# A change to a kernel

A Trainium2 kernel in raw Bass. Each change is traced through the code before it is run; then its result is given, and at the end why.

## The inputs

From the reference program:

~~~python
kernel_name = 'mk_conv_preact_d2_conv_nhwc256_r2_291665'
_drawn_inputs = setup_inputs
def setup_inputs(seed: int=0):
    np.random.seed(seed)
    _w = jnp.asarray
    def _rec_inputs():
        import jax
        import jax.numpy as jnp
        _gk = jax.random.key(seed)
        x = 7.22e-05 + 1 * jax.random.normal(jax.random.fold_in(_gk, 1), (32, 32, 32, 128), jnp.float32)
        return x
    x = _rec_inputs()
    def _L0_conv_setup():
        import jax, jax.numpy as jnp
        import numpy as np
        B, V, H, CIN, S = (32, 32, 32, 128, 128)
        key = jax.random.key(seed)
        k1, k2 = jax.random.split(key)
        x = jax.random.normal(k1, (B, V, H, CIN), dtype=jnp.float32)
        accumulators = jax.random.uniform(k2, (V, H, CIN, S), dtype=jnp.float32, minval=0.1, maxval=1.1)
        return {'x': x, 'accumulators': accumulators}
    _L0_conv_all = _L0_conv_setup()
    _L0_conv_in = {k: v for k, v in _L0_conv_all.items() if k in ('accumulators',)}
    del _L0_conv_all
    def _L1_conv_setup():
        import jax, jax.numpy as jnp
        import numpy as np
        NEG_SLOPE = 0.01
        LN_EPS = 1e-05
        L2_EPS = 1e-12
        key = jax.random.key(seed)
        ks = jax.random.split(key, 8)
        B, T, N, C = (16, 32, 32, 128)
        local_feat = jax.random.normal(ks[0], (B, T, N, C), dtype=jnp.float32)
        global_feat = jax.random.normal(ks[1], (B, C), dtype=jnp.float32)
        pos = jax.random.normal(ks[2], (B, T * N, 3), dtype=jnp.float32)
        adj_w = jax.random.normal(ks[3], (C, C), dtype=jnp.float32) * (1.0 / np.sqrt(C))
        affine_w = jax.random.normal(ks[4], (C, C), dtype=jnp.float32) * np.sqrt(2.0 / C)
        affine_b = jnp.zeros((C,), dtype=jnp.float32)
        ln_g = jnp.ones((C,), dtype=jnp.float32)
        ln_b = jnp.zeros((C,), dtype=jnp.float32)
        return {'local_feat': local_feat, 'global_feat': global_feat, 'pos': pos, 'adj_w': adj_w, 'affine_w': affine_w, 'affine_b': affine_b, 'ln_g': ln_g, 'ln_b': ln_b}
    _L1_conv_all = _L1_conv_setup()
    _L1_conv_in = {k: v for k, v in _L1_conv_all.items() if k in ('global_feat', 'pos', 'adj_w', 'affine_w', 'affine_b', 'ln_g', 'ln_b')}
    del _L1_conv_all
    return {'x': x, 'L0_conv_accumulators': _L0_conv_in['accumulators'], 'L1_conv_global_feat': _L1_conv_in['global_feat'], 'L1_conv_pos': _L1_conv_in['pos'], 'L1_conv_adj_w': _L1_conv_in['adj_w'], 'L1_conv_affine_w': _L1_conv_in['affine_w'], 'L1_conv_affine_b': _L1_conv_in['affine_b'], 'L1_conv_ln_g': _L1_conv_in['ln_g'], 'L1_conv_ln_b': _L1_conv_in['ln_b']}
def setup_inputs(seed=0):
    import zlib
    import numpy as np
    out = dict(_drawn_inputs(seed))
    spreads = {'L1_conv_affine_b': (0.0, 0.1), 'L1_conv_ln_g': (1.0, 0.2), 'L1_conv_ln_b': (0.0, 0.1)}
    factors = {}
    for name, (base, spread) in spreads.items():
        noise = np.random.default_rng([zlib.crc32(name.encode()), seed]).standard_normal(out[name].shape)
        drawn = base * np.exp(spread * noise) if base else spread * noise
        out[name] = jnp.asarray(drawn.astype(out[name].dtype))
    for name, factor in factors.items():
        out[name] = (out[name] * factor).astype(out[name].dtype)
    return out
~~~

## The kernel

This version passes the check below. Parts that the changes do not touch are left out, as marked.

~~~python
from contextlib import ExitStack
import concourse.bass as bass
import numpy as np
from concourse import mybir
F32 = mybir.dt.float32
F32R = mybir.dt.float32r
I32 = mybir.dt.int32
ALU = mybir.AluOpType
ACT = mybir.ActivationFunctionType
AX = mybir.AxisListType
P = 128
B = 32
NPOS = 1024
C = 128
G = 32
GC = C // G
GN_EPS, LN_EPS, NORM_MIN, SLOPE, SHARP = 1e-5, 1e-5, 1e-12, 0.01, 5.0
LIMIT = 24.0
Q = 4
CJ = 4
CP = Q * CJ
NCH = NPOS // CP
GP = 128
GCH = GP // CP
NGR = NPOS // GP
WS = 4
LOADS = 16
IPL = B // LOADS
PIECES = (2, 4)
NS = 12
TT = NPOS // P
HW = NPOS // 2
HT = TT // 2
UN = 2 * TT
RING = 4
LAG = 4
PAIRS = 3
AWAY = 5
BACK = 9
CAST = (3, 7, 11, 14)
QR = NPOS // Q
QH = HW // Q
def casts_before(g):
    return (g // UN) * len(CAST) + sum(k < g % UN for k in CAST)
def build(nc, x, acc, adj_w, aff_w, aff_b, ln_g, ln_b, out, norm_rows, factor_rows):
    ctx = ExitStack()
    with ctx:
        def sem(name):
            return ctx.enter_context(nc.semaphore(name))
        def sb(name, shape, dt=F32, c=ctx):
            return c.enter_context(nc.sbuf_tensor(name, shape, dt))
        X = sb("X", [P, B, NPOS])
# ... lines 53 to 59 left out
        Wlo = sb("Wlo", [P, C], F32R)
        lbc = sb("lbc", [P, 1])
        lb01 = sb("lb01", [P, 1])
        RS = sb("RS", [P, B])
        NB = sb("NB", [P, B])
        flag = sb("flag", [1, 1], I32)
        l0 = ExitStack()
        Wt = sb("Wt", [P, WS, CP, C], c=l0)
        LL = sb("LL", [P, 2, 2, CJ * C], c=l0)
        st = sb("st", [P, B, PIECES[1], 6], c=l0)
        same_group = sb("same_group", [P, P], c=l0)
        tmp = ExitStack()
        H = sb("H", [P, P], c=tmp)
        adj_sb = sb("adj_sb", [P, C], c=tmp)
        aff_sb = sb("aff_sb", [P, C], c=tmp)
# ... lines 75 to 78 left out
        col = sb("col", [P, 1], c=tmp)
        mask = sb("mask", [P, 1], c=tmp)
        dev = sb("dev", [P, B, PIECES[1], 2], c=tmp)
        gsum = sb("gsum", [P, B], c=tmp)
        gvar = sb("gvar", [P, B], c=tmp)
        mean = sb("mean", [P, B], c=tmp)
        vv = sb("vv", [P, B], c=tmp)
        lv = sb("lv", [P, B], c=tmp)
        yr = sb("yr", [P, B], c=tmp)
        ar = sb("ar", [P, B], c=tmp)
        tmp.close()
        ET = sb("ET", [P, 2, B, GP], c=l0)
        l0.close()
        l1 = ExitStack()
        ZB = sb("ZB", [P, NPOS], c=l1)
        SQ = sb("SQ", [P, NPOS], c=l1)
        nTh = sb("nTh", [P, 2, NPOS], F32R, l1)
        nTl = sb("nTl", [P, 2, NPOS], F32R, l1)
# ... lines 97 to 99 left out
        hl = sb("hl", [P, 4, HT, C], F32R, l1)
        Ph = sb("Ph", [P, RING, HW], F32R, l1)
        Pl = sb("Pl", [P, RING, HW], F32R, l1)
        OpF = sb("OpF", [P, 2, HW], c=l1)
        n2x = sb("n2x", [P, QR], c=l1)
        n2y = sb("n2y", [P, QR], c=l1)
        n2a = sb("n2a", [P, QR], c=l1)
# ... lines 107 to 111 left out
        room = [X[:, B - AWAY + i, :] for i in range(AWAY)]
        ZT = [ZB[:, :], room[0]]
# ... lines 114 to 117 left out
        GT = OpF[:, :, :].rearrange("p t c -> p (t c)")
        PS = ctx.enter_context(nc.psum_tensor("PS", [P, 8, 512], F32))
        TR = [PS[:, i, :] for i in (4, 5)]
        MISC = PS[:, 6, :]
        SETUP = PS[:, 7, :]
        SL = [PS[:, i, :] for i in range(RING)]
        OO = [PS[:, i, :] for i in (4, 5)]
        W0, W1 = PS[:, 6, :], PS[:, 7, :]
# ... lines 126 to 131 left out
        flag_ready = sem("flag_ready")
        image_loaded = [sem(f"image_loaded{i}") for i in range(LOADS)]
        weights_loaded = [sem(f"weights_loaded{i}") for i in range(WS)]
        stat_pieces = sem("stat_pieces")
        stat_steps = sem("stat_steps")
        stat_sums = sem("stat_sums")
        stat_roots = sem("stat_roots")
        exps_ready = sem("exps_ready")
# ... lines 140 to 143 left out
        x_added = sem("x_added")
        spilled = [sem(f"spilled{i}") for i in range(AWAY)]
# ... lines 146 to 148 left out
        z_ready = sem("z_ready")
# ... lines 150 to 154 left out
        rn_loaded = sem("rn_loaded")
        nT_ready = sem("nT_ready")
        nTh_ready = sem("nTh_ready")
        nTl_ready = sem("nTl_ready")
# ... lines 159 to 185 left out
        NCONST = 12
# ... lines 187 to 193 left out
        def place(b):
            return b if b < B - AWAY else b - (B - AWAY)
        def out_of(n):
            return pairs[n % PAIRS][:, 0, :]
        def fac_of(n):
            return pairs[n % PAIRS][:, 1, :]
        def broadcast(row):
            return row.unsqueeze(1).broadcast_to([1, P, row.shape[-1]])
        GD_TILE, GA_TILE, GP_TILE = 3, 1, 3
        GD_PREP, GA_PREP, GP_PREP = 18, 3, 5
        GD_FIN, GA_FIN, GP_FIN = 9, 2, 2
        GD = GD_PREP + TT * GD_TILE + 2 * GD_FIN
        GA = GA_PREP + TT * GA_TILE + 2 * GA_FIN
        GPE = GP_PREP + TT * GP_TILE + 2 * GP_FIN
        GM = 16 * (Q + 2 * (Q + 1))
        @block.sync
        def _(sp):
# ... lines 211 to 241 left out
            def bring_back(i):
                sp.dma_start(X[:, i, :], out[B - AWAY + i, :, :]).then_inc(returned, 16)
            def attention():
                sp.wait_ge(stat_steps, 2 * NS)
                for i in range(AWAY):
                    spill(i)
                for b in range(-2, B + 2):
# ... lines 249 to 284 left out
        def _(pool):
# ... lines 286 to 333 left out
            def add_residual(b, e):
                n = 2 * b + e
                pool.wait_ge(leaky_done, n + 1)
                xv = X[:, place(b), half(e)]
                pool.tensor_tensor(xv, xv, out_of(n), ALU.add).then_inc(residual_added, 1)
            def attention():
                for b in range(-1, B + 2):
                    if b >= 2:
                        add_residual(b - 2, 0)
                    if b + 1 < B:
# ... lines 344 to 355 left out
            with pool.If(bounded == 1):
                attention()
            with pool.Else():
                pool.wait_ge(stat_steps, 2 * NS)
        @block.scalar
        def _(act):
            act.preload_act_table_set("natural_log_exp_and_others")
            act.wait_ge(setup_products, 3)
            act.activation(squares[:, :], SETUP[:, 2 * C:3 * C], ACT.Square, accum_out=col[:, :]).then_inc(gram_squared, 1)
            def roots(turn):
                act.wait_ge(stat_steps, NS * turn + 8)
                act.activation(lv[:, :], vv[:, :], ACT.Ln).then_inc(stat_roots, 1)
                act.wait_ge(stat_roots, 2 * turn + 1)
                act.activation(yr[:, :], lv[:, :], ACT.Exp, scale=-0.5).then_inc(stat_roots, 1)
            def exps(g, images):
                for b in images:
                    act.activation(ET[:, g % 2, b, :], X[:, b, g * GP:(g + 1) * GP], ACT.Exp,
                                   bias=NB[:, b:b + 1], scale=RS[:, b:b + 1]).then_inc(exps_ready, 1)
            def logs(c):
                act.wait_ge(products_ready, c + 1)
                if c >= 2:
                    act.wait_ge(transposed, c - 1)
                u = c % 2
                act.activation(LL[:, u, :, :], PS[:, 2 * u:2 * u + 2, :], ACT.Ln).then_inc(logs_ready, 1)
            roots(0)
            act.wait_ge(stat_steps, NS)
            exps(0, range(B))
            per = B // GCH
            for c in range(NCH):
                g, i = divmod(c, GCH)
                if g + 1 < NGR:
                    if i == 0 and g:
                        act.wait_ge(products_ready, GCH * g)
                    exps(g + 1, range(i * per, (i + 1) * per))
                logs(c)
            roots(1)
            def token_squares(b):
                if b < 2:
                    act.wait_ge(stat_steps, 2 * NS)
                    if b:
                        act.wait_ge(spilled[0], 16)
                else:
                    act.wait_ge(nT_ready, b - 1)
                    act.wait_ge(values_made, 2 * (b - 1))
                if b == B - AWAY:
                    act.wait_ge(returned, 16 * AWAY)
                act.activation(ZT[b % 2], X[:, place(b), :], ACT.Square, bias=NB[:, b:b + 1], scale=RS[:, b:b + 1])\
                    .then_inc(sq_ready, 1)
            def norm_roots(b):
                act.wait_ge(n2_clamped, b + 1)
                act.activation(n2a[:, :], n2x[:, :], ACT.Ln).then_inc(n2_roots, 1)
                act.wait_ge(n2_roots, 2 * b + 1)
                if b:
                    act.wait_ge(n2_kept, 16 * b)
                act.activation(n2y[:, :], n2a[:, :], ACT.Exp, scale=-0.5).then_inc(n2_roots, 1)
            def tokens_upper(b):
                act.wait_ge(nT_ready, b + 1)
                act.activation(nTh[:, b % 2, :], SQ[:, :], ACT.Copy).then_inc(nTh_ready, 1)
            def queries_upper(b, e):
                act.wait_ge(queries_made, 2 * b + e + 1)
                if b and e == 0:
                    act.wait_ge(logits_ready, UN * (b - 1) + TT)
                act.activation(uTh[:, uslot(b, e), :], W0, ACT.Copy).then_inc(uTh_ready, 1)
            def values_upper(b, e):
                act.wait_ge(hf_ready, 2 * b + e + 1)
                if b >= 2:
                    act.wait_ge(attended, UN * (b - 2) + TT + HT * (e + 1))
                act.activation(hh[:, hslot(b, e), :, :].rearrange("p t c -> p (t c)"), hf[:, e, :], ACT.Copy)\
                    .then_inc(hh_ready, 1)
            def weights(b, k):
                g = UN * b + k
                sl = SL[g % RING]
                act.wait_ge(logits_ready, g + 1)
                if k not in CAST:
                    if g >= RING:
                        act.wait_ge(attended, g - RING + 1)
                    act.activation(Ph[:, g % RING, :], sl, ACT.Exp, scale=SHARP)
                act.activation(sl, sl, ACT.Exp, scale=SHARP).then_inc(weights_ready, 1)
            def take_output(b, e):
                n = 2 * b + e
                act.wait_ge(attended, UN * b + (e + 1) * TT)
                if n >= PAIRS:
                    act.wait_ge(residual_added, n - PAIRS + 1)
                elif n:
                    act.wait_ge(spilled[n], 16)
                act.activation(out_of(n), OO[e], ACT.Copy).then_inc(output_taken, 1)
                act.activation(fac_of(n), OO[e], ACT.Square).then_inc(output_taken, 1)
            def deviation_roots(b, e):
                n = 2 * b + e
# ... lines 445 to 454 left out
            def shift_rows(b, e):
                n = 2 * b + e
                act.wait_ge(y_made, n + 1)
                act.activation(out_of(n), (W1, W0)[e], ACT.Identity, bias=lb01[:, :], scale=SLOPE).then_inc(y_shifted, 1)
            def attention():
                for b in range(-2, B + 2):
                    for k in range(UN):
                        if 0 <= b < B:
                            weights(b, k)
                        if k == 0 and b >= 2:
                            shift_rows(b - 2, 1)
                        if k == 1 and 0 <= b + 1 < B:
                            values_upper(b + 1, 0)
                        if k == 3:
                            if 1 <= b <= B:
                                take_output(b - 1, 1)
                                deviation_roots(b - 1, 0)
                            if 0 <= b + 1 < B:
                                tokens_upper(b + 1)
                        if k == 4:
                            if 0 <= b + 1 < B:
                                values_upper(b + 1, 1)
                            if b + 2 < B:
                                token_squares(b + 2)
                        if k == 7 and b + 2 < B:
                            norm_roots(b + 2)
                        if k == 7 and 1 <= b <= B:
                            deviation_roots(b - 1, 1)
                        if k == 9 and 0 <= b + 1 < B:
                            queries_upper(b + 1, 0)
                        if k == 12 and 0 <= b + 1 < B:
                            queries_upper(b + 1, 1)
                        if k == 12 and 0 <= b < B:
                            take_output(b, 0)
                        if k == 13 and 1 <= b <= B:
                            shift_rows(b - 1, 0)
            def general():
                act.wait_ge(stat_steps, 2 * NS)
                with act.Fori(0, B) as b:
                    d, p, a = b * GD, b * GPE, b * GA
                    act.wait_ge(g_dve, d + 1)
# ... lines 496 to 517 left out
        def _(dve):
# ... lines 519 to 537 left out
            def piece(turn, m, b):
                w = NPOS // PIECES[turn]
                return dve.bn_stats(st[:, b, m, :], X[:, b, m * w:(m + 1) * w])
            def statistics(turn):
                pieces = PIECES[turn]
                parts = st[:, :, 0:pieces, :].rearrange("p b m (e s) -> p b m e s", s=3)
                d = dev[:, :, 0:pieces, :]
                at = NS * turn
                dve.wait_ge(stat_pieces, 1 + turn)
                dve.tensor_reduce(gsum[:, :], parts[:, :, :, :, 1], AX.XY, ALU.add).then_inc(stat_steps, 1)
                dve.wait_ge(stat_sums, 2 * turn + 1)
                dve.tensor_scalar(mean[:, :], MISC[:, 0:B], 1.0 / (2 * pieces * GC), None, ALU.mult)\
                    .then_inc(stat_steps, 1)
                dve.wait_ge(stat_steps, at + 2)
                dve.tensor_tensor(d, parts[:, :, :, :, 1],
                                  mean[:, :].unsqueeze(2).unsqueeze(3).broadcast_to([P, B, pieces, 2]),
                                  ALU.subtract).then_inc(stat_steps, 1)
                dve.wait_ge(stat_steps, at + 3)
                dve.tensor_tensor(d, d, d, ALU.mult).then_inc(stat_steps, 1)
                dve.wait_ge(stat_steps, at + 4)
                dve.tensor_reduce(gvar[:, :], d, AX.XY, ALU.add).then_inc(stat_steps, 1)
                dve.tensor_reduce(gsum[:, :], parts[:, :, :, :, 2], AX.XY, ALU.add).then_inc(stat_steps, 1)
                dve.wait_ge(stat_steps, at + 6)
                dve.scalar_tensor_tensor(out=gsum[:, :], in0=gvar[:, :], scalar=float(NPOS // (2 * pieces)),
                                         in1=gsum[:, :], op0=ALU.mult, op1=ALU.add).then_inc(stat_steps, 1)
                dve.wait_ge(stat_sums, 2 * turn + 2)
                dve.tensor_scalar(vv[:, :], MISC[:, B:2 * B], 1.0 / (NPOS * GC), GN_EPS, ALU.mult, ALU.add)\
                    .then_inc(stat_steps, 1)
                dve.wait_ge(stat_roots, 2 * turn + 2)
                dve.scalar_tensor_tensor(out=ar[:, :], in0=vv[:, :], scalar=-0.5, in1=yr[:, :], op0=ALU.mult,
                                         op1=ALU.mult).then_inc(stat_steps, 1)
                dve.wait_ge(stat_steps, at + 9)
                dve.tensor_tensor(ar[:, :], ar[:, :], yr[:, :], ALU.mult).then_inc(stat_steps, 1)
                dve.wait_ge(stat_steps, at + 10)
                dve.scalar_tensor_tensor(out=RS[:, :], in0=ar[:, :], scalar=1.5, in1=yr[:, :], op0=ALU.add,
                                         op1=ALU.mult).then_inc(stat_steps, 1)
                dve.wait_ge(stat_steps, at + 11)
                dve.scalar_tensor_tensor(out=NB[:, :], in0=mean[:, :], scalar=-1.0, in1=RS[:, :], op0=ALU.mult,
                                         op1=ALU.mult).then_inc(stat_steps, 1)
            for i in range(LOADS):
                dve.wait_ge(image_loaded[i], 16)
                for b in range(i * IPL, (i + 1) * IPL):
                    for m in range(PIECES[0]):
                        done = piece(0, m, b)
            done.then_inc(stat_pieces, 1)
            statistics(0)
            per = NCH // PIECES[1]
            ipc = B // per
            for c in range(NCH):
# ... lines 587 to 591 left out
                if m:
                    if i == 0:
                        dve.wait_ge(x_added, per * m)
                    for b in range(i * ipc, (i + 1) * ipc):
                        piece(1, m - 1, b)
            dve.wait_ge(x_added, NCH)
            for b in range(B):
                done = piece(1, PIECES[1] - 1, b)
            done.then_inc(stat_pieces, 1)
            statistics(1)
            def tokens(b):
                dve.wait_ge(n2_made, b + 1)
                dve.tensor_scalar(ZT[b % 2], X[:, place(b), :], RS[:, b:b + 1], NB[:, b:b + 1], ALU.mult, ALU.add)\
                    .then_inc(z_ready, 1)
            def clamp(b):
                dve.wait_ge(n2_made, b + 1)
                dve.tensor_scalar(n2x[:, :], W0[:, 0:QR], NORM_MIN**2, None, ALU.max).then_inc(n2_clamped, 1)
            def inverse_norms(b):
                dve.wait_ge(n2_roots, 2 * b + 2)
                dve.scalar_tensor_tensor(out=n2a[:, :], in0=n2x[:, :], scalar=-0.5, in1=n2y[:, :], op0=ALU.mult,
                                         op1=ALU.mult).then_inc(n2_steps, 1)
                dve.wait_ge(n2_steps, 3 * b + 1)
                dve.tensor_tensor(n2a[:, :], n2a[:, :], n2y[:, :], ALU.mult).then_inc(n2_steps, 1)
                dve.wait_ge(n2_steps, 3 * b + 2)
                dve.scalar_tensor_tensor(out=n2y[:, :], in0=n2a[:, :], scalar=1.5, in1=n2y[:, :], op0=ALU.add,
                                         op1=ALU.mult).then_inc(n2_steps, 1)
            def queries_lower(b, e):
                dve.wait_ge(uTh_ready, 2 * b + e + 1)
                dve.tensor_tensor(uTl[:, uslot(b, e), :], W0, uTh[:, uslot(b, e), :].bitcast(F32), ALU.subtract)\
                    .then_inc(uTl_ready, 1)
            def values_full(b, e):
                dve.wait_ge(values_made, 2 * b + e + 1)
                if b:
                    dve.wait_ge(hl_ready, 2 * (b - 1) + e + 1)
                elif e == 0:
                    dve.wait_ge(spilled[3], 16)
                dve.tensor_tensor(hf[:, e, :].rearrange("p (t c) -> p t c", c=C), W1.rearrange("p (t c) -> p t c", c=C),
                                  b1[:, :].unsqueeze(1).broadcast_to([P, HT, C]), ALU.add).then_inc(hf_ready, 1)
# ... lines 630 to 651 left out
            def leaky(b, e):
                n = 2 * b + e
                dve.wait_ge(y_shifted, n + 1)
                dve.scalar_tensor_tensor(out=out_of(n), in0=(W1, W0)[e], scalar=lbc[:, :], in1=out_of(n), op0=ALU.add,
                                         op1=ALU.max).then_inc(leaky_done, 1)
            def attention():
                for b in range(-2, B + 2):
                    for k in range(UN):
                        if 0 <= b < B:
                            weights(b, k)
                        if k == 0 and 0 <= b + 1 < B:
                            values_full(b + 1, 0)
                        if k == 0 and b >= 2:
                            leaky(b - 2, 1)
                        if k == 3 and 0 <= b + 1 < B:
                            values_full(b + 1, 1)
                        if k == 4 and 1 <= b <= B:
                            inverse_deviations(b - 1, 0)
                        if k == 6 and b + 2 < B:
                            clamp(b + 2)
                            tokens(b + 2)
                        if k == 7 and 1 <= b <= B:
                            inverse_deviations(b - 1, 1)
                        if k == 8 and b + 2 < B:
                            inverse_norms(b + 2)
                        if k == 9 and 0 <= b + 1 < B:
                            queries_lower(b + 1, 0)
                        if k == 12 and 0 <= b + 1 < B:
                            queries_lower(b + 1, 1)
                        if k == 13 and 1 <= b <= B:
                            leaky(b - 1, 0)
# ... lines 683 to 759 left out
            with dve.If(bounded == 1):
                attention()
            with dve.Else():
                dve.wait_ge(stat_steps, 2 * NS)
                general()
        @block.tensor
        def _(pe):
# ... lines 767 to 773 left out
                .then_inc(setup_products, 1)
            pe.wait_ge(gram_squared, 1)
            pe.matmul(SETUP[0:32, 3 * C:3 * C + 1], ones[:, :], col[:, :], start=True, stop=True).then_inc(bound_summed, 1)
            def sum_groups(turn):
                for h, step in enumerate((1, 7)):
                    pe.wait_ge(stat_steps, NS * turn + step)
                    pe.matmul(MISC[:, h * B:(h + 1) * B], same_group[:, :], gsum[:, :], start=True, stop=True)\
                        .then_inc(stat_sums, 1)
            sum_groups(0)
            def sums(c):
                u, slot = c % 2, c % WS
                pe.wait_ge(weights_loaded[slot], 16 * (c // WS + 1))
# ... lines 786 to 813 left out
                    transposes(c - 2)
                if c < NCH:
                    products(c)
            sum_groups(1)
            def three(out_, lh, ll, rh, rl, start=True, stop=True):
                pe.matmul(out_, lh, rh, start=start, stop=False)
                pe.matmul(out_, lh, rl, start=False, stop=False)
# ... lines 821 to 836 left out
            def norms(b):
                pe.wait_ge(sq_ready, b + 1)
                if b >= 3:
                    pe.wait_ge(q_steps, 3 * (2 * (b - 3)) + 1)
                elif b == 2:
                    pe.wait_ge(uTl_ready, 2)
                elif b == 1:
                    pe.wait_ge(n2_clamped, 1)
                norms_into(W0, ZT[b % 2]).then_inc(n2_made, 1)
# ... lines 846 to 901 left out
            def rows(b, e):
                n = 2 * b + e
                pe.wait_ge(output_scaled, n + 1)
                if e == 0:
                    pe.wait_ge(q_steps, 3 * (n + 1) + 1)
                elif b + 2 < B:
                    pe.wait_ge(uTl_ready, 2 * (b + 2) + 2)
                pe.matmul((W1, W0)[e], Bm[:, :], fac_of(n), start=True, stop=True).then_inc(y_made, 1)
            def attention():
                for b in range(-2, B + 2):
                    for k in range(UN):
                        g = UN * b + k - LAG
                        if 0 <= g < UN * B:
                            attend(g)
                        if 0 <= b < B:
                            logits(b, k)
                        if k == 0 and 0 <= b + 1 < B:
                            values(b + 1, 0)
                        if k == 0 and b >= 2:
                            rows(b - 2, 1)
                        if k == 3 and 0 <= b + 1 < B:
                            values(b + 1, 1)
                        if k == 3 and 1 <= b <= B:
                            deviations(b - 1, 0)
                        if k == 6 and b + 2 < B:
                            norms(b + 2)
                        if k == 7 and 1 <= b <= B:
                            deviations(b - 1, 1)
                        if k == 9 and 0 <= b + 1 < B:
                            queries(b + 1, 0)
                        if k == 12 and 0 <= b + 1 < B:
                            queries(b + 1, 1)
                        if k == 13 and 1 <= b <= B:
                            rows(b - 1, 0)
# ... lines 936 to 980 left out
            with pe.If(bounded == 1):
                attention()
            with pe.Else():
                general()
def kernel(x, L0_conv_accumulators, L1_conv_global_feat, L1_conv_pos, L1_conv_adj_w, L1_conv_affine_w,
           L1_conv_affine_b, L1_conv_ln_g, L1_conv_ln_b):
    import concourse.bacc as bacc
# ... lines 988 to 999 left out
    ins = [nc.dram_tensor(k, v.shape, F32, kind="ExternalInput").ap() for k, v in arrays.items()]
    out = nc.dram_tensor("out", (B, C, NPOS), F32, kind="ExternalOutput").ap()
    norm_rows = nc.dram_tensor("norm_rows", (B, NPOS), F32, kind="Internal").ap()
    factor_rows = nc.dram_tensor("factor_rows", (2 * B, HW), F32, kind="Internal").ap()
# ... lines 1004 to 1007 left out
~~~

## The check

Each version is built for the chip and then run in the instruction-level simulator with its race detector on. The run must end, and the outputs must be finite and agree with the reference within bounds. A version can fail by a data race, a semaphore race, a deadlock, NaN or inf, wrong values, a read of memory that it has not written, or a refusal by the build. The simulator fills memory that was never written with NaN and refuses most reads of bytes that still belong to an earlier tile. The race detector takes semaphore waits and drains, with what follows from them, as order. Queue order serves between TensorE's matmuls and transposes, except in the row-tile case below; on another engine it does not order a compute instruction's write after an earlier compute instruction's read, whatever the distance. It also counts as data races, when nothing orders them, two engines on one PSUM bank and 32-partition quadrant, reads included; two matmuls from different row tiles of one tiling mode into one bank and quadrant; and two Pool instructions in which different Q7 cores both read or both write the same 16 partitions, the cores being counted from each operand's start partition. A wait on an engine's compute instruction covers its earlier compute instructions. Most reads of SBUF or PSUM bytes last written under another tensor's name are refused, padding included.

## Change 1, to the kernel above

~~~diff
--- before.py
+++ after.py
@@ -28,6 +28,7 @@
 IPL = B // LOADS
 PIECES = (2, 4)
 NS = 12
+BATCHES = ((0, 0, 16), (0, 16, 26), (0, 26, 32), (1, 0, 4), (1, 4, 32))
 TT = NPOS // P
 HW = NPOS // 2
 HT = TT // 2
@@ -68,6 +69,11 @@
         LL = sb("LL", [P, 2, 2, CJ * C], c=l0)
         st = sb("st", [P, B, PIECES[1], 6], c=l0)
         same_group = sb("same_group", [P, P], c=l0)
+        gsum = sb("gsum", [P, B], c=l0)
+        gvar = sb("gvar", [P, B], c=l0)
+        mean = sb("mean", [P, B], c=l0)
+        vv = sb("vv", [P, B], c=l0)
+        yr = sb("yr", [P, B], c=l0)
         tmp = ExitStack()
         H = sb("H", [P, P], c=tmp)
         adj_sb = sb("adj_sb", [P, C], c=tmp)
@@ -79,13 +85,6 @@
         col = sb("col", [P, 1], c=tmp)
         mask = sb("mask", [P, 1], c=tmp)
         dev = sb("dev", [P, B, PIECES[1], 2], c=tmp)
-        gsum = sb("gsum", [P, B], c=tmp)
-        gvar = sb("gvar", [P, B], c=tmp)
-        mean = sb("mean", [P, B], c=tmp)
-        vv = sb("vv", [P, B], c=tmp)
-        lv = sb("lv", [P, B], c=tmp)
-        yr = sb("yr", [P, B], c=tmp)
-        ar = sb("ar", [P, B], c=tmp)
         tmp.close()
         ET = sb("ET", [P, 2, B, GP], c=l0)
         l0.close()
@@ -119,6 +118,7 @@
         PS = ctx.enter_context(nc.psum_tensor("PS", [P, 8, 512], F32))
         TR = [PS[:, i, :] for i in (4, 5)]
         MISC = PS[:, 6, :]
+        LATE = PS[:, 5, :]
         SETUP = PS[:, 7, :]
         SL = [PS[:, i, :] for i in range(RING)]
         OO = [PS[:, i, :] for i in (4, 5)]
@@ -133,6 +133,7 @@
         image_loaded = [sem(f"image_loaded{i}") for i in range(LOADS)]
         weights_loaded = [sem(f"weights_loaded{i}") for i in range(WS)]
         stat_pieces = sem("stat_pieces")
+        away_read = sem("away_read")
         stat_steps = sem("stat_steps")
         stat_sums = sem("stat_sums")
         stat_roots = sem("stat_roots")
@@ -242,7 +243,7 @@
             def bring_back(i):
                 sp.dma_start(X[:, i, :], out[B - AWAY + i, :, :]).then_inc(returned, 16)
             def attention():
-                sp.wait_ge(stat_steps, 2 * NS)
+                sp.wait_ge(x_added, NCH)
                 for i in range(AWAY):
                     spill(i)
                 for b in range(-2, B + 2):
@@ -337,7 +338,9 @@
                 xv = X[:, place(b), half(e)]
                 pool.tensor_tensor(xv, xv, out_of(n), ALU.add).then_inc(residual_added, 1)
             def attention():
-                for b in range(-1, B + 2):
+                for e in (0, 1):
+                    values_lower(0, e)
+                for b in range(B + 2):
                     if b >= 2:
                         add_residual(b - 2, 0)
                     if b + 1 < B:
@@ -356,17 +359,18 @@
             with pool.If(bounded == 1):
                 attention()
             with pool.Else():
-                pool.wait_ge(stat_steps, 2 * NS)
+                pool.wait_ge(stat_steps, 5 * NS)
         @block.scalar
         def _(act):
             act.preload_act_table_set("natural_log_exp_and_others")
             act.wait_ge(setup_products, 3)
             act.activation(squares[:, :], SETUP[:, 2 * C:3 * C], ACT.Square, accum_out=col[:, :]).then_inc(gram_squared, 1)
-            def roots(turn):
-                act.wait_ge(stat_steps, NS * turn + 8)
-                act.activation(lv[:, :], vv[:, :], ACT.Ln).then_inc(stat_roots, 1)
-                act.wait_ge(stat_roots, 2 * turn + 1)
-                act.activation(yr[:, :], lv[:, :], ACT.Exp, scale=-0.5).then_inc(stat_roots, 1)
+            def roots(i):
+                _, lo, hi = BATCHES[i]
+                act.wait_ge(stat_steps, NS * i + 8)
+                act.activation(yr[:, lo:hi], vv[:, lo:hi], ACT.Ln).then_inc(stat_roots, 1)
+                act.wait_ge(stat_roots, 2 * i + 1)
+                act.activation(yr[:, lo:hi], yr[:, lo:hi], ACT.Exp, scale=-0.5).then_inc(stat_roots, 1)
             def exps(g, images):
                 for b in images:
                     act.activation(ET[:, g % 2, b, :], X[:, b, g * GP:(g + 1) * GP], ACT.Exp,
@@ -377,9 +381,11 @@
                     act.wait_ge(transposed, c - 1)
                 u = c % 2
                 act.activation(LL[:, u, :, :], PS[:, 2 * u:2 * u + 2, :], ACT.Ln).then_inc(logs_ready, 1)
-            roots(0)
-            act.wait_ge(stat_steps, NS)
-            exps(0, range(B))
+            act.wait_ge(flag_ready, 1)
+            for i in range(3):
+                roots(i)
+                act.wait_ge(stat_steps, NS * (i + 1))
+                exps(0, range(*BATCHES[i][1:]))
             per = B // GCH
             for c in range(NCH):
                 g, i = divmod(c, GCH)
@@ -388,13 +394,16 @@
                         act.wait_ge(products_ready, GCH * g)
                     exps(g + 1, range(i * per, (i + 1) * per))
                 logs(c)
-            roots(1)
+            roots(3)
             def token_squares(b):
-                if b < 2:
-                    act.wait_ge(stat_steps, 2 * NS)
-                    if b:
-                        act.wait_ge(spilled[0], 16)
+                if b == 0:
+                    act.wait_ge(stat_steps, 4 * NS)
+                elif b == 1:
+                    act.wait_ge(spilled[0], 16)
+                    act.wait_ge(away_read, 1)
                 else:
+                    if b == BATCHES[3][2]:
+                        act.wait_ge(stat_steps, 5 * NS)
                     act.wait_ge(nT_ready, b - 1)
                     act.wait_ge(values_made, 2 * (b - 1))
                 if b == B - AWAY:
@@ -456,23 +465,35 @@
                 n = 2 * b + e
                 act.wait_ge(y_made, n + 1)
                 act.activation(out_of(n), (W1, W0)[e], ACT.Identity, bias=lb01[:, :], scale=SLOPE).then_inc(y_shifted, 1)
+            def opening():
+                token_squares(0)
+                norm_roots(0)
+                token_squares(1)
+                for e in (0, 1):
+                    values_upper(0, e)
+                tokens_upper(0)
+                norm_roots(1)
+                queries_upper(0, 0)
+                roots(4)
+                queries_upper(0, 1)
             def attention():
-                for b in range(-2, B + 2):
+                opening()
+                for b in range(B + 2):
                     for k in range(UN):
-                        if 0 <= b < B:
+                        if b < B:
                             weights(b, k)
                         if k == 0 and b >= 2:
                             shift_rows(b - 2, 1)
-                        if k == 1 and 0 <= b + 1 < B:
+                        if k == 1 and b + 1 < B:
                             values_upper(b + 1, 0)
                         if k == 3:
                             if 1 <= b <= B:
                                 take_output(b - 1, 1)
                                 deviation_roots(b - 1, 0)
-                            if 0 <= b + 1 < B:
+                            if b + 1 < B:
                                 tokens_upper(b + 1)
                         if k == 4:
-                            if 0 <= b + 1 < B:
+                            if b + 1 < B:
                                 values_upper(b + 1, 1)
                             if b + 2 < B:
                                 token_squares(b + 2)
@@ -480,16 +501,17 @@
                             norm_roots(b + 2)
                         if k == 7 and 1 <= b <= B:
                             deviation_roots(b - 1, 1)
-                        if k == 9 and 0 <= b + 1 < B:
+                        if k == 9 and b + 1 < B:
                             queries_upper(b + 1, 0)
-                        if k == 12 and 0 <= b + 1 < B:
+                        if k == 12 and b + 1 < B:
                             queries_upper(b + 1, 1)
-                        if k == 12 and 0 <= b < B:
+                        if k == 12 and b < B:
                             take_output(b, 0)
                         if k == 13 and 1 <= b <= B:
                             shift_rows(b - 1, 0)
             def general():
-                act.wait_ge(stat_steps, 2 * NS)
+                roots(4)
+                act.wait_ge(stat_steps, 5 * NS)
                 with act.Fori(0, B) as b:
                     d, p, a = b * GD, b * GPE, b * GA
                     act.wait_ge(g_dve, d + 1)
@@ -538,49 +560,77 @@
             def piece(turn, m, b):
                 w = NPOS // PIECES[turn]
                 return dve.bn_stats(st[:, b, m, :], X[:, b, m * w:(m + 1) * w])
-            def statistics(turn):
-                pieces = PIECES[turn]
-                parts = st[:, :, 0:pieces, :].rearrange("p b m (e s) -> p b m e s", s=3)
-                d = dev[:, :, 0:pieces, :]
-                at = NS * turn
-                dve.wait_ge(stat_pieces, 1 + turn)
-                dve.tensor_reduce(gsum[:, :], parts[:, :, :, :, 1], AX.XY, ALU.add).then_inc(stat_steps, 1)
-                dve.wait_ge(stat_sums, 2 * turn + 1)
-                dve.tensor_scalar(mean[:, :], MISC[:, 0:B], 1.0 / (2 * pieces * GC), None, ALU.mult)\
+            def parts(i):
+                turn, lo, hi = BATCHES[i]
+                return st[:, lo:hi, 0:PIECES[turn], :].rearrange("p b m (e s) -> p b m e s", s=3)
+            def deviation(i):
+                turn, lo, hi = BATCHES[i]
+                if turn:
+                    return dev[:, lo:hi, :, :]
+                return st[:, lo:hi, 2, 0:4].rearrange("p b (m e) -> p b m e", e=2)
+            def batch_sums(i):
+                _, lo, hi = BATCHES[i]
+                dve.wait_ge(stat_pieces, i + 1)
+                if i:
+                    dve.wait_ge(stat_sums, 2 * i)
+                dve.tensor_reduce(gsum[:, lo:hi], parts(i)[:, :, :, :, 1], AX.XY, ALU.add).then_inc(stat_steps, 1)
+            def batch_squares(i):
+                turn, lo, hi = BATCHES[i]
+                pieces, at, d = PIECES[turn], NS * i, deviation(i)
+                dve.wait_ge(stat_sums, 2 * i + 1)
+                dve.tensor_scalar(mean[:, lo:hi], (LATE if i == 4 else MISC)[:, lo:hi], 1.0 / (2 * pieces * GC), None, ALU.mult)\
                     .then_inc(stat_steps, 1)
                 dve.wait_ge(stat_steps, at + 2)
-                dve.tensor_tensor(d, parts[:, :, :, :, 1],
-                                  mean[:, :].unsqueeze(2).unsqueeze(3).broadcast_to([P, B, pieces, 2]),
+                dve.tensor_tensor(d, parts(i)[:, :, :, :, 1],
+                                  mean[:, lo:hi].unsqueeze(2).unsqueeze(3).broadcast_to([P, hi - lo, pieces, 2]),
                                   ALU.subtract).then_inc(stat_steps, 1)
                 dve.wait_ge(stat_steps, at + 3)
                 dve.tensor_tensor(d, d, d, ALU.mult).then_inc(stat_steps, 1)
                 dve.wait_ge(stat_steps, at + 4)
-                dve.tensor_reduce(gvar[:, :], d, AX.XY, ALU.add).then_inc(stat_steps, 1)
-                dve.tensor_reduce(gsum[:, :], parts[:, :, :, :, 2], AX.XY, ALU.add).then_inc(stat_steps, 1)
+                dve.tensor_reduce(gvar[:, lo:hi], d, AX.XY, ALU.add).then_inc(stat_steps, 1)
+                dve.tensor_reduce(gsum[:, lo:hi], parts(i)[:, :, :, :, 2], AX.XY, ALU.add).then_inc(stat_steps, 1)
                 dve.wait_ge(stat_steps, at + 6)
-                dve.scalar_tensor_tensor(out=gsum[:, :], in0=gvar[:, :], scalar=float(NPOS // (2 * pieces)),
-                                         in1=gsum[:, :], op0=ALU.mult, op1=ALU.add).then_inc(stat_steps, 1)
-                dve.wait_ge(stat_sums, 2 * turn + 2)
-                dve.tensor_scalar(vv[:, :], MISC[:, B:2 * B], 1.0 / (NPOS * GC), GN_EPS, ALU.mult, ALU.add)\
+                dve.scalar_tensor_tensor(out=gsum[:, lo:hi], in0=gvar[:, lo:hi], scalar=float(NPOS // (2 * pieces)),
+                                         in1=gsum[:, lo:hi], op0=ALU.mult, op1=ALU.add).then_inc(stat_steps, 1)
+            def batch_variances(i):
+                _, lo, hi = BATCHES[i]
+                dve.wait_ge(stat_sums, 2 * i + 2)
+                dve.tensor_scalar(vv[:, lo:hi], (LATE if i == 4 else MISC)[:, B + lo:B + hi], 1.0 / (NPOS * GC), GN_EPS, ALU.mult, ALU.add)\
                     .then_inc(stat_steps, 1)
-                dve.wait_ge(stat_roots, 2 * turn + 2)
-                dve.scalar_tensor_tensor(out=ar[:, :], in0=vv[:, :], scalar=-0.5, in1=yr[:, :], op0=ALU.mult,
-                                         op1=ALU.mult).then_inc(stat_steps, 1)
+            def batch_scales(i):
+                _, lo, hi = BATCHES[i]
+                at = NS * i
+                v, y, a = vv[:, lo:hi], yr[:, lo:hi], gvar[:, lo:hi]
+                dve.wait_ge(stat_roots, 2 * i + 2)
+                dve.scalar_tensor_tensor(out=a, in0=v, scalar=-0.5, in1=y, op0=ALU.mult, op1=ALU.mult)\
+                    .then_inc(stat_steps, 1)
                 dve.wait_ge(stat_steps, at + 9)
-                dve.tensor_tensor(ar[:, :], ar[:, :], yr[:, :], ALU.mult).then_inc(stat_steps, 1)
+                dve.tensor_tensor(a, a, y, ALU.mult).then_inc(stat_steps, 1)
                 dve.wait_ge(stat_steps, at + 10)
-                dve.scalar_tensor_tensor(out=RS[:, :], in0=ar[:, :], scalar=1.5, in1=yr[:, :], op0=ALU.add,
-                                         op1=ALU.mult).then_inc(stat_steps, 1)
+                dve.scalar_tensor_tensor(out=RS[:, lo:hi], in0=a, scalar=1.5, in1=y, op0=ALU.add, op1=ALU.mult)\
+                    .then_inc(stat_steps, 1)
                 dve.wait_ge(stat_steps, at + 11)
-                dve.scalar_tensor_tensor(out=NB[:, :], in0=mean[:, :], scalar=-1.0, in1=RS[:, :], op0=ALU.mult,
-                                         op1=ALU.mult).then_inc(stat_steps, 1)
+                dve.scalar_tensor_tensor(out=NB[:, lo:hi], in0=mean[:, lo:hi], scalar=-1.0, in1=RS[:, lo:hi],
+                                         op0=ALU.mult, op1=ALU.mult).then_inc(stat_steps, 1)
             for i in range(LOADS):
                 dve.wait_ge(image_loaded[i], 16)
                 for b in range(i * IPL, (i + 1) * IPL):
                     for m in range(PIECES[0]):
                         done = piece(0, m, b)
-            done.then_inc(stat_pieces, 1)
-            statistics(0)
+                if (i + 1) * IPL in [hi for _, _, hi in BATCHES[0:3]]:
+                    done.then_inc(stat_pieces, 1)
+                for at, batch in ((7, 0), (12, 1)):
+                    if i == at:
+                        batch_sums(batch)
+                    if i == at + 1:
+                        batch_squares(batch)
+                    if i == at + 2:
+                        batch_variances(batch)
+                        batch_scales(batch)
+            batch_sums(2)
+            batch_squares(2)
+            batch_variances(2)
+            batch_scales(2)
             per = NCH // PIECES[1]
             ipc = B // per
             for c in range(NCH):
@@ -595,10 +645,17 @@
                     for b in range(i * ipc, (i + 1) * ipc):
                         piece(1, m - 1, b)
             dve.wait_ge(x_added, NCH)
-            for b in range(B):
-                done = piece(1, PIECES[1] - 1, b)
-            done.then_inc(stat_pieces, 1)
-            statistics(1)
+            def last_pieces(lo, hi):
+                for b in range(lo, hi):
+                    done = piece(1, PIECES[1] - 1, b)
+                return done
+            last_pieces(0, 4).then_inc(stat_pieces, 1)
+            batch_sums(3)
+            last_pieces(B - AWAY, B - AWAY + 2)
+            batch_squares(3)
+            last_pieces(B - AWAY + 2, B).then_inc(away_read, 1)
+            batch_variances(3)
+            batch_scales(3)
             def tokens(b):
                 dve.wait_ge(n2_made, b + 1)
                 dve.tensor_scalar(ZT[b % 2], X[:, place(b), :], RS[:, b:b + 1], NB[:, b:b + 1], ALU.mult, ALU.add)\
@@ -654,16 +711,47 @@
                 dve.wait_ge(y_shifted, n + 1)
                 dve.scalar_tensor_tensor(out=out_of(n), in0=(W1, W0)[e], scalar=lbc[:, :], in1=out_of(n), op0=ALU.add,
                                          op1=ALU.max).then_inc(leaky_done, 1)
+            def first_tokens():
+                dve.wait_ge(z_ready, 1)
+                dve.wait_ge(rn_loaded, 16)
+                dve.tensor_tensor(SQ[:, :], ZT[0], SQ[:, :], ALU.mult).then_inc(nT_ready, 1)
+            def first_tokens_lower():
+                dve.wait_ge(nTh_ready, 1)
+                dve.tensor_tensor(nTl[:, 0, :], SQ[:, :], nTh[:, 0, :].bitcast(F32), ALU.subtract).then_inc(nTl_ready, 1)
+            def opening():
+                last_pieces(4, 8)
+                clamp(0)
+                tokens(0)
+                last_pieces(8, 10)
+                inverse_norms(0)
+                last_pieces(10, 16)
+                values_full(0, 0)
+                last_pieces(16, 20)
+                values_full(0, 1)
+                clamp(1)
+                tokens(1)
+                first_tokens()
+                last_pieces(20, 22)
+                first_tokens_lower()
+                inverse_norms(1)
+                queries_lower(0, 0)
+                last_pieces(22, B - AWAY).then_inc(stat_pieces, 1)
+                batch_sums(4)
+                queries_lower(0, 1)
+                batch_squares(4)
+                batch_variances(4)
+                batch_scales(4)
             def attention():
-                for b in range(-2, B + 2):
+                opening()
+                for b in range(B + 2):
                     for k in range(UN):
-                        if 0 <= b < B:
+                        if b < B:
                             weights(b, k)
-                        if k == 0 and 0 <= b + 1 < B:
+                        if k == 0 and b + 1 < B:
                             values_full(b + 1, 0)
                         if k == 0 and b >= 2:
                             leaky(b - 2, 1)
-                        if k == 3 and 0 <= b + 1 < B:
+                        if k == 3 and b + 1 < B:
                             values_full(b + 1, 1)
                         if k == 4 and 1 <= b <= B:
                             inverse_deviations(b - 1, 0)
@@ -674,9 +762,9 @@
                             inverse_deviations(b - 1, 1)
                         if k == 8 and b + 2 < B:
                             inverse_norms(b + 2)
-                        if k == 9 and 0 <= b + 1 < B:
+                        if k == 9 and b + 1 < B:
                             queries_lower(b + 1, 0)
-                        if k == 12 and 0 <= b + 1 < B:
+                        if k == 12 and b + 1 < B:
                             queries_lower(b + 1, 1)
                         if k == 13 and 1 <= b <= B:
                             leaky(b - 1, 0)
@@ -760,7 +848,12 @@
             with dve.If(bounded == 1):
                 attention()
             with dve.Else():
-                dve.wait_ge(stat_steps, 2 * NS)
+                last_pieces(4, B - AWAY).then_inc(stat_pieces, 1)
+                batch_sums(4)
+                batch_squares(4)
+                batch_variances(4)
+                batch_scales(4)
+                dve.wait_ge(stat_steps, 5 * NS)
                 general()
         @block.tensor
         def _(pe):
@@ -774,12 +867,14 @@
                 .then_inc(setup_products, 1)
             pe.wait_ge(gram_squared, 1)
             pe.matmul(SETUP[0:32, 3 * C:3 * C + 1], ones[:, :], col[:, :], start=True, stop=True).then_inc(bound_summed, 1)
-            def sum_groups(turn):
-                for h, step in enumerate((1, 7)):
-                    pe.wait_ge(stat_steps, NS * turn + step)
-                    pe.matmul(MISC[:, h * B:(h + 1) * B], same_group[:, :], gsum[:, :], start=True, stop=True)\
-                        .then_inc(stat_sums, 1)
-            sum_groups(0)
+            def sum_groups(i, h):
+                _, lo, hi = BATCHES[i]
+                pe.wait_ge(stat_steps, NS * i + (1, 7)[h])
+                pe.matmul((LATE if i == 4 else MISC)[:, h * B + lo:h * B + hi], same_group[:, :], gsum[:, lo:hi], start=True, stop=True)\
+                    .then_inc(stat_sums, 1)
+            for i in range(3):
+                for h in (0, 1):
+                    sum_groups(i, h)
             def sums(c):
                 u, slot = c % 2, c % WS
                 pe.wait_ge(weights_loaded[slot], 16 * (c // WS + 1))
@@ -814,7 +909,8 @@
                     transposes(c - 2)
                 if c < NCH:
                     products(c)
-            sum_groups(1)
+            for h in (0, 1):
+                sum_groups(3, h)
             def three(out_, lh, ll, rh, rl, start=True, stop=True):
                 pe.matmul(out_, lh, rh, start=start, stop=False)
                 pe.matmul(out_, lh, rl, start=False, stop=False)
@@ -907,19 +1003,29 @@
                 elif b + 2 < B:
                     pe.wait_ge(uTl_ready, 2 * (b + 2) + 2)
                 pe.matmul((W1, W0)[e], Bm[:, :], fac_of(n), start=True, stop=True).then_inc(y_made, 1)
+            def opening():
+                norms(0)
+                for e in (0, 1):
+                    values(0, e)
+                norms(1)
+                queries(0, 0)
+                sum_groups(4, 0)
+                queries(0, 1)
+                sum_groups(4, 1)
             def attention():
-                for b in range(-2, B + 2):
+                opening()
+                for b in range(B + 2):
                     for k in range(UN):
                         g = UN * b + k - LAG
                         if 0 <= g < UN * B:
                             attend(g)
-                        if 0 <= b < B:
+                        if b < B:
                             logits(b, k)
-                        if k == 0 and 0 <= b + 1 < B:
+                        if k == 0 and b + 1 < B:
                             values(b + 1, 0)
                         if k == 0 and b >= 2:
                             rows(b - 2, 1)
-                        if k == 3 and 0 <= b + 1 < B:
+                        if k == 3 and b + 1 < B:
                             values(b + 1, 1)
                         if k == 3 and 1 <= b <= B:
                             deviations(b - 1, 0)
@@ -927,9 +1033,9 @@
                             norms(b + 2)
                         if k == 7 and 1 <= b <= B:
                             deviations(b - 1, 1)
-                        if k == 9 and 0 <= b + 1 < B:
+                        if k == 9 and b + 1 < B:
                             queries(b + 1, 0)
-                        if k == 12 and 0 <= b + 1 < B:
+                        if k == 12 and b + 1 < B:
                             queries(b + 1, 1)
                         if k == 13 and 1 <= b <= B:
                             rows(b - 1, 0)
@@ -981,6 +1087,8 @@
             with pe.If(bounded == 1):
                 attention()
             with pe.Else():
+                for h in (0, 1):
+                    sum_groups(4, h)
                 general()
 def kernel(x, L0_conv_accumulators, L1_conv_global_feat, L1_conv_pos, L1_conv_adj_w, L1_conv_affine_w,
            L1_conv_affine_b, L1_conv_ln_g, L1_conv_ln_b):
~~~

### Trace

1. Hunks in order.
   - `BATCHES`: five statistics batches, images 0-16, 16-26, 26-32 (turn 0) and 0-4, 4-32 (turn 1).
   - SBUF: `gsum, gvar, mean, vv, yr` move from `tmp` to `l0`; `lv, ar` go. `dev` stays in `tmp`, and `ET` is allocated after `tmp.close()`, so it overlays `tmp`.
   - PSUM: `LATE` = bank 5, shared with `TR[1]` and `OO[1]`.
   - New semaphore `away_read`.
   - SP: the spill gate becomes `x_added >= NCH`.
   - Pool: `values_lower(0, e)` first, loop from 0; Else waits 5*NS.
   - ACT: `roots(i)` per batch, `flag_ready` wait, `exps(0, ...)` per batch, new `token_squares` waits, `opening`.
   - DVE: batch functions, deviations kept in `st` for turn 0, split `last_pieces`, `opening`, an Else tail.
   - PE: `sum_groups(i, h)`, `opening`, an Else tail.

2. Liveness of `l0` during the opening. `l0` closes before `l1` opens, so `ZB, SQ, nTh, ...` overlay `Wt, LL, st, same_group, gsum, ...`. Before the change, `statistics(1)` ended before any l1 write. Now batch 4 reads `st`, `same_group`, `gsum`, `dev` while the opening writes l1 tensors. Which bytes overlap?
   l0 starts at a base. `Wt`: WS*CP*C*4 = 4*16*128*4 = 32768 B. `LL`: 2*2*512*4 = 8192, to 40960. `st`: 32*4*6*4 = 3072, to 44032. `same_group` 512, to 44544. The five [P,32] tensors, 128 each, to 45184. Then `tmp`: `H` 512, `adj_sb` 512, `aff_sb` 512, unseen lines 75-78, `col`, `mask`, `dev` 32*4*2*4 = 1024.
   `ET` = 2*32*128*4 = 32768, from 45184 to 77952.

3. l1 from the same base: `ZB` 4096, `SQ` 8192, `nTh` 8192 to 16384, `nTl` to 24576, lines 97-99 unseen (uTh, uTl, hf, hh likely), `hl` 4*4*128*4 = 8192, `Ph` 4*512*4 = 8192, `Pl` 8192, `OpF` 4096, `n2x`, `n2y`, `n2a` 1024 each.
   Unseen: `hf[:, e, :]` is [P,2,512] = 4096; `hh` indexed by hslot with four halves, 8192; `uTh`, `uTl` by uslot, unknown counts. If `uTh` and `uTl` have 3 halves (2048 each), 6144 apiece; with 4, 8192. Only names for uTh, uTl, hf, hh must fit in lines 97-99, three lines.

4. Where do st (40960-44032), same_group and the small tensors to 45184, and `dev` (about 47-50 KB) land? With uTh, uTl at 4096 (2 halves): 24576+8192 = 32768; hf 36864; hh 45056; that would put hh over `st`. With the order hidden, the overlay cannot be placed. ACT's `values_upper(0, e)` writes hh in the opening, before batch 4. hh halves 0 and 1 occupy only the first 4096 B of hh in that layout, 36864-40960: just short of `st`. Interesting: with hslot(0,e) in 0,1 nothing touches `st` there. `hl` halves 0 and 1 are written by Pool in `values_lower(0, e)`: at 45056-49152 in that layout, clear of the small tensors ending at 45184 only if hl starts there or later. This is 128 B inside `yr` in that layout; but uTh counts are not shown, so the layout is a guess.

5. Is a different uslot count known? `queries_upper` for b, e=0 waits `logits_ready >= UN*(b-1)+TT`: all uses of half 0 of image b-1 are done, while half 1 of b-1 is still in use. For e=1 there is no further wait, so with 2 slots uslot(b,1) would overwrite half 1 of b-1 while its logits run; k==12 of b-1 has logits 8-15 active. So 2 slots would race; 3 slots fit. (b,0) can take the slot of (b-1,0), done by the wait at UN*(b-1)+TT. So uTh and uTl are [P,3,512], 6144 each. Step 4's layout is corrected: 24576+12288 = 36864 after uTh, uTl. Then hf to 40960, hh to 49152, hl to 57344 (if lines 97-99 hold uTh/uTl, hf, hh in that order).

6. Under this layout hh occupies 40960-49152, precisely over `st`. `values_upper(0,0)` would write 40960-43008 while `st` rows still take pieces. That would be a fault, if hf precedes hh. If hh comes before hf: hh 36864-45056, halves 0-1 at 36864-40960, again short of `st`; hf 45056-49152 then meets `yr` (45056-45184) and `tmp`. The order is not printed. The alternative is that l1's slots were arranged otherwise: hslot may return other indices. A fault cannot be assigned from unseen lines; `n2x` and `OpF` at 57344+24576 = 73728+ are clear of everything live, beyond `dev`.

7. `dev` under `ET`: batch 3 writes `dev` after `x_added >= NCH`. ET's readers are PE `products`, finished by then. But "most reads of SBUF or PSUM bytes last written under another tensor's name are refused": `d` is written under `dev` at batch 3 for images 0-4 and read there; batch 4 writes images 4-32 and reads those. In turn 0, `deviation` uses `st[:, lo:hi, 2, 0:4]`, since `exps(0, ...)` already fills ET at that time. That closes the ET hazard. Piece 2 of `st` is written in turn 1 by `piece(1, 2, b)` later on the DVE, after reads by the `tensor_reduce` whose step was waited (`at + 6`).

8. `ET` overwriting set-up tensors in `tmp`: `exps(0,0..16)` starts at 45184, over `H`, `adj_sb`, `squares`, `col`, `mask`. ACT now waits `act.wait_ge(flag_ready, 1)`, which follows `bound_summed` from the `ones`/`col` matmul; set-up products precede it on PE. That wait closes the set-up reads.

9. `gsum` hazards. `sum_groups(i,0)` reads `gsum[:, lo:hi]` on PE; DVE's overwrite in `batch_squares` follows `stat_sums >= 2*i+1`. `batch_sums(i)` waits `stat_sums >= 2*i`. Step counts per batch: sums 1; mean 2; subtract 3; square 4; two reduces 5, 6; combine 7; vv 8; then 9-12. That matches `(1, 7)[h]`, `+8` and NS=12. `ar` is replaced by `gvar`, whose last read (step 7) is behind PE's wait and `stat_sums`.
   In the first loop, `i == 7` follows image 16, `i == 12` follows image 26 (13*2): `stat_pieces` 1, 2, 3. At i=12, `batch_sums(1)` and at 13, 14 the rest; batch 0 used 7, 8, 9. Fine.

10. MISC and bank conflicts. Batch i's PE write into bank 6 follows step NS*i+1, after DVE's earlier reads of MISC. `MISC[:, lo:hi]` at different columns with `start=True` clears bits only, data kept. Bank 6 is also W0: `norms(0)` follows sum_groups(3) on PE, but DVE's batch 3 read of MISC (step 8) must precede; `sq_ready` comes after `stat_steps >= 4*NS`. Closed. Bank 5 (LATE): `TR[1]` reads by DVE end at `x_added >= NCH`, known to DVE before `batch_sums(4)`. `attend` writes OO[1] from g = TT, and logits wait for uTl of DVE's `queries_lower`; only `(0,1)` comes between, but `batch_variances(4)` reads LATE later. OO[1] needs g=8 and DVE `weights(0, 3)` issued after the opening; CAST includes 3, so attend(3) needs DVE past batch 4. Closed by DVE order plus `weights_ready`-like waits.

11. Deadlock. PE: norms(0), values(0,·), norms(1), queries(0,0), sums(4,0), queries(0,1), sums(4,1). norms(1) waits `n2_clamped >= 1`, from `clamp(0)`; `sq_ready >= 2` needs `spilled[0]` and `away_read`. `queries(0,1)` shares W0 and needs `uTl_ready` 1, given before `batch_sums(4)`. DVE then `queries_lower(0,1)` waits uTh 2: ACT runs `roots(4)` before `queries_upper(0,1)`. `roots(4)` waits `stat_steps >= 4*NS+8`, i.e. DVE's `batch_variances(4)`, which stands after `queries_lower(0,1)` in DVE order. Is that a cycle?

12. DVE `opening`: `batch_sums(4)` ; `queries_lower(0, 1)` ; `batch_squares(4)` ; `batch_variances(4)`. `queries_lower(0,1)` does `dve.wait_ge(uTh_ready, 2)`. ACT `opening`: `queries_upper(0, 0)` ; `roots(4)` ; `queries_upper(0, 1)`. `uTh_ready` reaches 2 only from `queries_upper(0,1)`, which ACT issues after `roots(4)`; `roots(4)` waits step 56, but after `batch_sums(4)` the DVE stands at 49. ACT waits for DVE, DVE waits for ACT. `uTh_ready` has no other printed incrementer. The cycle has no exit on the `bounded == 1` branch.

13. Is that branch taken? `bounded` comes from `flag`, a bound compared with `LIMIT = 24.0`; the version is tuned around `attention`. Inputs have `adj_w` scaled 1/sqrt(C), `ln_g` near 1; unit tokens give a logit of at most 5 times the spectral norm of `adj_w`. adj_w's norm is about 2, a Frobenius-type bound of the Gram may be a few, so 24 is plausible. In the other branch no cycle shows: `roots(4)` in `general`, DVE tail and PE tail match.

14. Ranking. The overlay question in step 6 rests on hidden lines; a write there would come before the stall, yet the author's opening puts those writes deliberately. The cross-wait of ACT and DVE is printed on both sides and holds on every schedule. The forecast is a hang in the opening.

Verdict before the run: it deadlocks (chance of passing: 4 in 100).

### Result

The version deadlocked.

~~~text
DeadlockException: Deadlock detected!
simulate(): machine quiescent with 42 timeline(s) still parked — deadlock:
  core 0 I-1006: parked on SemWait { wait: SyncWait { sync_type: semaphore, id: 161, ant_name: Some("hh_ready"), wait_mode: sem_ge_imm, wait_value: Some(3), wait_reg: None }, receive_overhead_ns: 35 }
  core 0 I-10957: parked on SemWait { wait: SyncWait { sync_type: semaphore, id: 129, ant_name: Some("stat_steps"), wait_mode: sem_ge_imm, wait_value: Some(55), wait_reg: None }, receive_overhead_ns: 29 }
  core 0 I-2052: parked on SemWait { wait: SyncWait { sync_type: semaphore, id: 129, ant_name: Some("stat_steps"), wait_mode: sem_ge_imm, wait_value: Some(56), wait_reg: None }, receive_overhead_ns: 8 }
[cut]
~~~

## Trying a fix

Step 12 found this fault: the wait for stat_steps 56 is the Scalar engine in roots(4), and 55 is the TensorE wait of sum_groups(4, 1). The printed message is cut before any uTh_ready wait. A repair is to issue queries_upper(0, 1) before roots(4).

~~~diff
--- before.py
+++ after.py
@@ -475,6 +475,6 @@
                 norm_roots(1)
                 queries_upper(0, 0)
+                queries_upper(0, 1)
                 roots(4)
-                queries_upper(0, 1)
             def attention():
                 opening()
~~~

TensorE has already passed queries(0, 1) when it waits for 55, so queries_upper(0, 1) can run, uTh_ready reaches 2, and the Vector engine goes on to steps 50 to 56, which free roots(4). No count changes. The remaining risk is the overlay of l0 and tmp by l1: batch 4 writes dev, vv and yr while Pool may still read hf or write hl, and the layout rests on left-out lines. A pass is likelier than not. Chance of passing: 77 in 100.

The patched version failed with a data race.

~~~text
RaceCondition: Single-core race (core 0)
WRITE(dev) without proper synchronization with prior op WRITE(hl) which is Pool instruction #85, but this WRITE is only synchronized with Pool instructions through #83.
Prior Instruction I-1001 :  PL TensorTensor wait:S[hh_ready]>=2 out=[dt.float32r@hl_set+512:[[2048, 128], [1, 512]]] in=[dt.float32@X_set+31232:[[32768, 128], [1, 512]], dt.float32@hh_set+512:[[2048, 128], [1, 512]]] op=AluOpType.subtract  update:S[hl_ready]++1
Current Instruction I-5840 : DVE TensorTensor wait:S[stat_steps]>=50 out=[dt.float32@dev_set+32:[[256, 128], [1, 224]]] in=[dt.float32@st_set+97:[[768, 128], [3, 224]], dt.float32@mean_set+4:[[32, 128], [1, 28], [0, 4], [0, 2]]] op=AluOpType.subtract  update:S[stat_steps]++1
~~~

### A second try, on top of the first

The first fault is gone: the Vector engine now passes queries_lower(0, 1) and waits for stat_steps 50. Another fault shows. The step-3 write of batch_squares(4) covers dev for images 4 to 31; the prior write is Pool's values_lower(0, 1) into hl + 512, behind hh_ready 2. Both tensors share bytes: dev lies in tmp, hl in l1, and moving batch 4 into opening made them live together. A wait on hl_ready would only order the damage, since attention still needs hl. By the printed sizes, with uTh, uTl and hh likely in the left-out lines, hl starts near 45056, so yr (45056 to 45184) meets it as well. A repair is to move hl's early halves away. Exchanging hl and the equally large Pl frees those bytes without growth; moving dev into l0 would add 1024 bytes.

~~~diff
--- before.py
+++ after.py
@@ -97,7 +97,7 @@
         uTl = sb("uTl", [P, 3, HW], F32R, l1)
         hh = sb("hh", [P, 4, HT, C], F32R, l1)
+        Pl = sb("Pl", [P, RING, HW], F32R, l1)
+        Ph = sb("Ph", [P, RING, HW], F32R, l1)
         hl = sb("hl", [P, 4, HT, C], F32R, l1)
-        Ph = sb("Ph", [P, RING, HW], F32R, l1)
-        Pl = sb("Pl", [P, RING, HW], F32R, l1)
         OpF = sb("OpF", [P, 2, HW], c=l1)
         n2x = sb("n2x", [P, QR], c=l1)
~~~

Pl is likely written by the Vector engine alone, after batch 4, whose waits up to step 59 cover the last reads of dev and yr. Ph keeps its place, and the Scalar engine writes it after step 56. The hl halves now lie over old ET bytes, whose readers precede x_added and thus hh_ready. All totals stay equal. The risk is a further overlap in left-out allocations, such as uTl over st, or an unseen writer of Pl. Chance of passing: 77 in 100.

The patched version passed the check.

The run confirms the two patches together: it reported no deadlock and no race on the path that it ran; it was not run on a chip. It cures the fault and keeps the batches, but `roots(4)` now starts only behind `queries_upper(0, 1)`. Moving `queries_lower(0, 1)` behind `batch_variances(4)` on DVE would also break the cycle. The first forecast's `hf` risk to `dev` is false: "X_set+31232" puts it in X. The place of `hl` and the writer of `Pl` were guesses at left-out lines.

## Why change 1 failed

The rule for the hang, from the code: a wait holds everything behind it on its engine. Before the change `statistics(1)` and `roots(1)` ended before the attention code, so no such pair of waits could interlock. The Trainium skill's hang page names unsatisfiable semaphore waits as a hang cause, so a chip would hang too.

The second fault has its own rule: tensors that share bytes may not be live together on those bytes. `tmp` and `l1` may overlay each other only where the last statistics access ends before the first `l1` write to the same bytes. The old order gave that, with `sq_ready` and everything later behind 2*NS steps. A semaphore can order two writes, but it cannot keep values that are still needed under one of them.

The trace in hindsight. The forecast of a hang was right; steps 11 and 12 decided it. The parked wait on `hh_ready` settles step 13's guess about the branch, since `hh_ready` belongs to `attention`.

Step 6 is false in "57344+24576 = 73728+": that sum is 81920; 57344+16384 gives 73728.

Steps 3 to 6 place `hf` in `l1` by guess; `dve.wait_ge(spilled[3], 16)` before its first write points to spilled X space, and the race message confirms it. Without `hf`, and with three halves each for `uTh` and `uTl`, `hh` likely ends at 45056 and `hl` starts there, over all 128 B of `yr`. No run showed that overlap by itself. The overlap of `dev` with `hl` was shown: step 2 asked which bytes overlap, and step 7 checked `dev` only against `ET`. In the patched version `Pl` takes the place of `hl`, and the early halves of `hl` lie higher.

Steps 8, 10 and 13 rest partly on left-out lines.

To carry over. When work is interleaved into a shared opening on several in-order engines, list each engine's issue order and check that the waits close no cycle: no wait may need an increment that stands behind a wait which itself needs, directly or through further engines, something queued behind the first. Then check that the new phase has not begun to write any bytes that the old phase still uses.
